# A change to a kernel

A Trainium2 kernel in raw Bass. Each change is traced through the code before it is run; then its result is given, and at the end why.

## The inputs

The reference program's inputs, by name, type and shape:

~~~text
x: float32 [2, 2048, 512]
ctx_1024: float32 [2, 77, 512]
L0_attn_W_in: float32 [1552, 512]
L0_attn_conv_w: float32 [1536, 4]
L0_attn_conv_b: float32 [1536]
L0_attn_A_param: float32 [16]
L0_attn_dt_bias: float32 [16]
L0_attn_W_out: float32 [512, 512]
L0_xattn_q_w: float32 [512, 512]
L0_xattn_q_b: float32 [512]
L0_xattn_k_w: float32 [512, 512]
L0_xattn_k_b: float32 [512]
L0_xattn_v_w: float32 [512, 512]
L0_xattn_v_b: float32 [512]
L0_xattn_o_w: float32 [512, 512]
L0_xattn_o_b: float32 [512]
L0_ffn_slot_query: float32 [1, 16, 512]
L0_ffn_d_Wq: float32 [512, 512]
L0_ffn_d_Wk: float32 [512, 512]
L0_ffn_d_Wv: float32 [512, 512]
L0_ffn_d_Wo: float32 [512, 512]
L0_ffn_d_bq: float32 [512]
L0_ffn_d_bk: float32 [512]
L0_ffn_d_bv: float32 [512]
L0_ffn_d_bo: float32 [512]
L0_ffn_c_Wq: float32 [512, 512]
L0_ffn_c_Wk: float32 [512, 512]
L0_ffn_c_Wv: float32 [512, 512]
L0_ffn_c_Wo: float32 [512, 512]
L0_ffn_c_bq: float32 [512]
L0_ffn_c_bk: float32 [512]
L0_ffn_c_bv: float32 [512]
L0_ffn_c_bo: float32 [512]
L0_ffn_e_ln_g: float32 [16, 512]
L0_ffn_e_ln_b: float32 [16, 512]
L0_ffn_e_W1: float32 [16, 512, 2048]
L0_ffn_e_b1: float32 [16, 2048]
L0_ffn_e_Wg: float32 [16, 512, 2048]
L0_ffn_e_bg: float32 [16, 2048]
L0_ffn_e_W2: float32 [16, 2048, 512]
L0_ffn_e_b2: float32 [16, 512]
~~~

## The kernel

This version passes the check below. Parts that the changes do not touch are left out, as marked.

~~~python
from contextlib import ExitStack
import concourse.bass as bass
import concourse.mybir as mybir
F32 = mybir.dt.float32
ALU = mybir.AluOpType
ACT = mybir.ActivationFunctionType
AX = mybir.AxisListType
P = 128
BATCH, SEQ, D = 2, 2048, 512
TOKENS = BATCH * SEQ
TILES = TOKENS // P
CHUNKS = SEQ // P
KC = D // P
HEADS = 16
HD = D // HEADS
HG = P // HD
GROUPS = HEADS // HG
# ... lines 18 to 21 left out
CTX = 77
SLOTS = 16
SROWS = HEADS * SLOTS
SM = SROWS // P
EXPERTS = 16
F = 2048
# ... lines 28 to 30 left out
KROWS = HG * CTX
PIECE = -(-KROWS // 3)
PIECES = [min(PIECE, KROWS - i * PIECE) for i in range(3)]
UNIT = 4096
UNITS = 6
FQ = F // 4
def broadcast(ap, shape):
    return ap.broadcast_to(shape)
# ... lines 39 to 48 left out
    def sb(self, name, shape):
        size = 1
        for n in shape[1:]:
            size *= n
        if self.arena is not None and self.used + size <= UNITS * UNIT:
            flat = self.arena[0:shape[0], self.used:self.used + size]
            self.used += size
            return shaped(flat, shape)
        return self.stack.enter_context(self.nc.sbuf_tensor(f"{self.tag}_{name}", shape, F32))
    def banks(self, n=8):
        return [self.stack.enter_context(self.nc.psum_tensor(f"{self.tag}_bank{i}", [P, 512], F32)) for i in range(n)]
    def sem(self, name):
        self.taken.append(self.nc.alloc_semaphore(f"{self.tag}_{name}"))
        return self.taken[-1]
    def sems(self, *names):
        return {n: self.sem(n) for n in names}
    def pair(self, name):
        return [self.sem(f"{name}{i}") for i in range(2)]
def shaped(flat, shape):
    names = "abcd"[:len(shape) - 1]
    dims = dict(zip(names, shape[1:]))
    return flat.rearrange(f"p ({' '.join(names)}) -> p {' '.join(names)}", **dims)
def wait_later(eng, sem, value):
    if not isinstance(value, int) or value > 0:
        eng.wait_ge(sem, value)
# ... lines 74 to 77 left out
        bias = st.sb("bias", [P, 1])
# ... lines 79 to 102 left out
        bk = st.sb("bk", [P, GROUPS])
# ... lines 104 to 107 left out
        bank = st.banks()
        s = st.sems("consts", "zeros", "small", "wdt_in", "ctx_in", "kw_in", "vw_in", "qw_in", "kT_in", "blk_used",
                    "dt_ready", "softplus", "dt_steps", "a_ready", "a_turned", "atok_ready", "cum_ready", "exp_ready",
                    "sums1", "sums2", "carry_steps", "norm_steps", "tables_ready", "k_ready", "v_ready", "vtok_ready",
                    "vbd_in", "q_ready", "sq_ready", "m1_ready", "kbias_ready", "kbd_done", "m1_done")
# ... lines 113 to 201 left out
                        last = nc.tensor.transpose(bank[6 + b][:, sub * P:(sub + 1) * P], arow[:, b, sub * P:(sub + 1) * P], hold["ident"][:])
# ... lines 203 to 276 left out
                        last = nc.vector.tensor_scalar(hold["kbd"][r, :, g, h, :],
                                                       bank[2 + g // 2][r, (g % 2) * 256:(g % 2) * 256 + BATCH * CTX].rearrange("p (b s) -> p b s", b=BATCH),
                                                       kb[r, g:g + 1], None, ALU.add)
# ... lines 280 to 300 left out
                    nc.vector.tensor_tensor(hold["rate"][:, b, :, :], pos[:, 0, :, :], rnorm[:, b, :, :], ALU.mult).then_inc(s["tables_ready"], 1)
# ... lines 302 to 313 left out
        last = nc.vector.bn_stats(stats[:, i, 0:6], x[i])
# ... lines 315 to 318 left out
        last = nc.vector.bn_aggr(stats[:, i, 6:8], stats[:, i, 0:6])
# ... lines 320 to 332 left out
        last = nc.vector.scalar_tensor_tensor(y, t, 1.5, y, ALU.add, ALU.mult)
        last.then_inc(sem, 1)
    dve.wait_ge(sem, first + LN_STEPS)
def layernorm(nc, dve, sem, first, x, stats, out):
    norm_factors(nc, dve, sem, first, x, stats)
    for i in range(len(x)):
        last = nc.vector.tensor_scalar(out[i], x[i], stats[:, i, 6:7], stats[:, i, 9:10], ALU.subtract, ALU.mult)
    return last
def mixer_weights(sp, io, hold, sem):
    for dst, src in ((hold["win"], io["WinT"][:, 0:CONV].rearrange("(k p) n -> p k n", p=P)), (hold["wout"], io["WoutT"].rearrange("(k p) n -> p k n", p=P)),
                     (hold["taps"], io["conv_w"]), (hold["convb"], io["conv_b"])):
        sp.dma_start(dst[:], src).then_inc(sem, 16)
MIXER_WEIGHTS = 4 * 16
def mixer_stage(nc, io, hold):
    with Stage(nc, "mix", hold["arena"]) as st:
# ... lines 348 to 358 left out
        rate = st.sb("rate", [P, BATCH, HEADS, HD])
# ... lines 360 to 362 left out
        stats = st.sb("stats", [P, BATCH, 12])
        x1 = [st.sb(f"x1_{i}", [P, BATCH, D]) for i in range(2)]
        bank = st.banks()
# ... lines 366 to 368 left out
        s = st.sems("zeros", "proj_done", "proj_out", "halo_done", "convC", "convB", "convX", "conv_tap", "conv_tapX",
                    "cbd_done", "b_turned", "btok_done", "x_turned", "xs_done", "scores_done", "scores_masked", "state_done",
                    "state_added", "y_done", "rate_done", "rate_turned", "rateT_done", "yT_done", "out_done", "res_done",
                    "ln_step", "x1_done")
# ... lines 373 to 376 left out
        def load_turned(sp, c, u):
            wait_later(sp, s["proj_done"], 3 * (c - 1))
            sp.dma_start(xT[u][:], io["xT"].rearrange("(k p) n -> p k n", p=P)[:, :, bass.ds(c * P, P)]).then_inc(xT_in[u], 16)
# ... lines 380 to 399 left out
                last = nc.tensor.transpose(BTURN[:, g * P:(g + 1) * P], conv[u][:, 4 + g, :], hold["ident"][:])
# ... lines 401 to 403 left out
                last = nc.tensor.transpose(XTURN[:, g * P:(g + 1) * P], conv[u][:, 8 + g, :], hold["ident"][:])
# ... lines 405 to 438 left out
                    last = nc.tensor.transpose(RATE[b][:, g * P:(g + 1) * P], rate[:, b, g * HG:(g + 1) * HG, :], hold["ident"][:])
# ... lines 440 to 553 left out
        with nc.Block() as block:
# ... lines 555 to 560 left out
                def step(c, u, half):
                    if ahead(c, 3):
                        load_turned(sp, c + 3, 1 - u)
                    if before(c, 2):
                        store(sp, c - 2, u)
                    if ahead(c, 1):
                        load_residual(sp, c + 1, 1 - u)
# ... lines 568 to 579 left out
                def step(c, u, half):
                    turn(pe, c, u)
                    score(pe, c, u, 0)
                    score(pe, c, u, 1)
                    add_to_state(pe, c)
                    score(pe, c, u, 2)
                    score(pe, c, u, 3)
                    weigh_steps(pe, c, u)
                    if ahead(c, 2):
                        project(pe, c + 2, u, half + 1, 0)
                    turn_rates(pe, c)
                    if ahead(c, 2):
                        project(pe, c + 2, u, half + 1, 1)
                        project(pe, c + 2, u, half + 1, 2)
                    project_out(pe, c)
                chunks(pe, step)
            @block.scalar
            def _(act):
# ... lines 598 to 606 left out
                def step(c, u, half):
                    take_b(act, c)
                    if ahead(c, 2):
                        take_projection(act, c + 2, u, 0)
                    take_rates(act, c)
                    if ahead(c, 2):
                        take_projection(act, c + 2, u, 1)
                        take_projection(act, c + 2, u, 2)
                    if ahead(c, 1):
                        spread_c(act, c + 1, 1 - u)
                    if ahead(c, 3):
                        pass_halo(act, c + 2, u)
                    if ahead(c, 1):
                        spread_rates(act, c + 1)
                chunks(act, step)
            @block.gpsimd
            def _(pool):
# ... lines 624 to 629 left out
                def step(c, u, half):
                    if ahead(c, 1):
                        convolve_x(pool, c + 1, 1 - u)
                chunks(pool, step)
            @block.vector
            def _(dve):
# ... lines 636 to 638 left out
                def step(c, u, half):
                    weigh_x(dve, c)
                    mask_scores(dve, c)
                    advance_state(dve, c)
                    if before(c, 1):
                        norm(dve, c - 1, 1 - u, half - 1 + u)
                    rate_outputs(dve, c)
                    if ahead(c, 1):
                        convolve(dve, c + 1, 1 - u)
# ... lines 648 to 662 stand in the diff
        wq = st.sb("wq", [P, KC, D])
# ... lines 664 to 678 left out
        stats = st.sb("stats", [P, 1, 12])
        x2 = [st.sb(f"x2_{i}", [P, D]) for i in range(2)]
        x2T = [st.sb(f"x2T{i}", [P, KC, P]) for i in range(2)]
# ... lines 682 to 689 left out
        bank = st.banks()
        SC, AV, TURN, OUT, SLOT, TOK = bank[0:3], bank[3], bank[4], bank[5], bank[6], bank[7]
# ... lines 692 to 698 left out
        HEADS_OF = [(i * SB, min((i + 1) * SB, HEADS)) for i in range(3)]
# ... lines 700 to 714 left out
                last = nc.tensor.transpose(TOK[:, k * P:(k + 1) * P], x1[u][:, k * P:(k + 1) * P], hold["ident"][:])
# ... lines 716 to 739 left out
                    last = nc.tensor.transpose(SC[i][0:w, g * P:(g + 1) * P], pr[:].rearrange("p h s -> p (h s)")[:, at:at + w], hold["ident"][:])
# ... lines 741 to 746 left out
                    last = nc.tensor.matmul(AV[:, g * P:(g + 1) * P], prT[0:w, i, g * P:(g + 1) * P], hold["vbd"][0:w, b, i, g, :],
                                            start=(i == 0), stop=(i == 2))
# ... lines 749 to 753 left out
                last = nc.tensor.transpose(TURN[:, k * P:(k + 1) * P], y[:, k * P:(k + 1) * P], hold["ident"][:])
# ... lines 755 to 765 left out
                last = nc.tensor.transpose(TURN[:, k * P:(k + 1) * P], x2[u][:, k * P:(k + 1) * P], hold["ident"][:])
# ... lines 767 to 779 left out
                last = nc.tensor.transpose(SLOT[:, SROWS + m * P:SROWS + (m + 1) * P], sp_pr[:, m, :], hold["ident"][:])
# ... lines 781 to 915 left out
        with nc.Block() as block:
            @block.sync
            def _(sp):
# ... lines 919 to 923 left out
                sp.dma_start(ob[:], broadcast(io["o_b"].rearrange("(o n) -> o n", o=1), [P, D])).then_inc(s["weights_in"], 16)
                def step(t, u, half, seq):
                    if ahead(t, 2):
                        load(sp, t + 2, u)
# ... lines 928 to 933 stand in the diff
                tiles(sp, step)
# ... lines 935 to 940 left out
            def _(pe):
# ... lines 942 to 947 left out
                def step(t, u, half, seq):
# ... lines 949 to 976 left out
            def _(act):
# ... lines 978 to 980 left out
                def step(t, u, half, seq):
                    take_probsT(act, t)
                    if before(t, 1):
                        take_x2T(act, t - 1, 1 - u, half - 1 + u)
                        slot_exponents(act, t - 1)
                    take_yT(act, t)
                    if before(t, 1):
                        take_slotsT(act, t - 1)
                    if ahead(t, 2):
                        take_x1T(act, t + 2)
                    if ahead(t, 1):
                        exponents(act, t + 1)
# ... lines 993 to 997 left out
            def _(dve):
# ... lines 999 to 1005 left out
                def step(t, u, half, seq):
# ... lines 1007 to 1029 left out
            def _(pool):
                pool.wait_ge(s["weights_in"], 4 * 16)
                add_bias(pool, 0, 0, 0)
                def step(t, u, half, seq):
                    if ahead(t, 1):
# ... lines 1035 to 1055 stand in the diff
        fold = st.sb("fold", [P, ROWS])
# ... lines 1057 to 1101 stand in the diff
            for i in range(4):
                last = nc.tensor.transpose(bank[2][:, i * P:(i + 1) * P], gu[:].rearrange("r (p i) -> r i p", i=4)[:, i, :], hold["ident"][:])
            last.then_inc(s["gu_turned"], 1)
            pe.wait_ge(s["guT_done"], e + 1)
# ... lines 1106 to 1119 stand in the diff
            nc.vector.tensor_tensor(pm[u][:], quarter[:], broadcast(pick[:, bass.ds(e, 1), :], [P, 4, ROWS]), ALU.mult).then_inc(s["hm_done"], 1)
        def combine_up(dve, e):
            dve.wait_ge(s["silu_done"], 2 * e + 2)
            wait_later(dve, s["gu_turned"], e)
            nc.vector.tensor_tensor(gu[:], up[:], gate[:], ALU.mult).then_inc(s["gu_done"], 1)
            dve.wait_ge(s["gu_turned"], e + 1)
            wait_later(dve, unit_used[5], e)
            nc.vector.tensor_copy(guT[:].rearrange("p i r -> p (i r)"), bank[2][:]).then_inc(s["guT_done"], 1)
        def activate(act, e):
            wait_later(act, s["gu_done"], e)
            for w, dst in ((0, up), (1, gate)):
                act.wait_ge(s["up_done"], 2 * e + w + 1)
                nc.scalar.activation(dst[:], bank[w][:], ACT.Silu).then_inc(s["silu_done"], 1)
        def experts(eng, body):
            for e in (0, 1):
                body(e, e)
            with eng.Fori(1, EXPERTS // 2 - 1) as i:
                for u in (0, 1):
                    body(2 * i + u, u)
            for e in (EXPERTS - 2, EXPERTS - 1):
                body(e, e % 2)
# ... lines 1141 to 1174 stand in the diff
                nc.gpsimd.affine_select(out=p4, in_=p4, compare_op=ALU.not_equal, fill=1.0, base=0,
                                        pattern=[[1, EXPERTS], [0, BATCH], [-1, SLOTS]], channel_multiplier=0).then_inc(s["consts"], 1)
                for q in range(4):
# ... lines 1178 to 1192 stand in the diff
                    for m in range(SM):
                        i = b * SM + m
                        pe.wait_ge(s["zn_done"], i + 1)
# ... lines 1196 to 1202 stand in the diff
                        last = nc.tensor.matmul(bank[4][:, g * P:(g + 1) * P], dwv[:, k, g * P:(g + 1) * P],
                                                znT[:, k, :, g * HG * SLOTS:(g + 1) * HG * SLOTS], start=(k == 0), stop=(k == KC - 1))
                last.then_inc(s["ao_done"], 1)
                pe.wait_ge(s["aoT_done"], 1)
                for g in range(GROUPS):
                    last = nc.tensor.matmul(bank[5][0:ROWS, :], aoT[:, g, :, :], dwo[:, g, :], start=(g == 0), stop=(g == GROUPS - 1))
# ... lines 1209 to 1231 stand in the diff
                    for g in range(GROUPS):
# ... lines 1233 to 1246 stand in the diff
                            last = nc.tensor.matmul(out[j * half:(j + 1) * half, :], vbd[:, 2 * m + j, b, :, :], cwo[:, 2 * m + j, :], start=True, stop=True)
                        last.then_inc(s["vo_done"], 1)
            @block.scalar
            def _(act):
                for i in range(BATCH * SM):
                    act.wait_ge(s["zn_turned"], i + 1)
# ... lines 1253 to 1261 stand in the diff
                                     ACT.Copy, scale=SCALE).then_inc(s["m2_out"], 1)
            @block.vector
            def _(dve):
                nc.vector.reciprocal(rsum[:], hold["sum"][:]).then_inc(s["rsum_done"], 1)
                dve.wait_ge(s["rsum_done"], 1)
# ... lines 1267 to 1292 stand in the diff
                dve.wait_ge(s["consts"], 6)
                masked(dve, 0, 0)
                def step(e, u):
                    if not (isinstance(e, int) and e == EXPERTS - 1):
                        masked(dve, e + 1, 1 - u)
# ... lines 1298 to 1330 stand in the diff
        den = st.sb("den", [P, T2 * HEADS])
        rden = [st.sb(f"rden{i}", [P, T2 * HEADS]) for i in range(2)]
        prT = [st.sb(f"prT{i}", [P, T2, SM, P]) for i in range(2)]
        xr = [st.sb(f"xr{i}", [P, T2, D]) for i in range(2)]
        stats = [st.sb(f"stats{i}", [P, T2, 12]) for i in range(2)]
        out = [st.sb(f"out{i}", [P, T2, D]) for i in range(2)]
# ... lines 1337 to 1353 stand in the diff
        def score(pe, i, u, half, b):
            pe.wait_ge(x2T_in[u], 16 * (half + 1))
# ... lines 1356 to 1362 stand in the diff
            pe.wait_ge(s["normed"], i + 1)
            wait_later(pe, s["prT_done"], i - 1)
            for j in range(T2):
                for m in range(SM):
                    at = (j * SM + m) * P
                    last = nc.tensor.transpose(bank[2 + u][:, at:at + P], pr[u][:, j, m * P:(m + 1) * P], hold["ident"][:])
# ... lines 1369 to 1374 left out
                    last = nc.tensor.matmul(bank[4 + 2 * u + j][:], prT[u][:, j, m, :], hold["vo"][:, b, m, :], start=(m == 0), stop=(m == SM - 1))
# ... lines 1376 to 1437 left out
        def ahead(i, n):
            return not isinstance(i, int) or i + n <= LAST
# ... lines 1440 to 1448 stand in the diff
                        load_turned(sp, i + 3, 1 - u)
                    if ahead(i, 1):
                        load_tokens(sp, i + 1, 1 - u)
                    if before(i, 1):
                        store(sp, i - 1, 1 - u)
# ... lines 1454 to 1458 left out
            def _(pe):
# ... lines 1460 to 1462 left out
                def step(i, u, half, seq):
                    if ahead(i, 2):
                        score(pe, i + 2, u, half + 1, seq(2))
                    project_out(pe, i, u, seq(0))
                    if ahead(i, 1):
                        turn(pe, i + 1, 1 - u)
                steps(pe, step)
            @block.scalar
            def _(act):
# ... lines 1472 to 1474 left out
                def step(i, u, half, seq):
                    if ahead(i, 2):
                        exponents(act, i + 2, u)
                    if ahead(i, 1):
                        take_turned(act, i + 1, 1 - u)
                    normalise(act, i, u, half)
                steps(act, step)
            @block.vector
            def _(dve):
# ... lines 1484 to 1486 left out
                def step(i, u, half, seq):
                    if ahead(i, 2):
                        take_scores(dve, i + 2, u, seq(2))
                    residual(dve, i, u, half)
                    if ahead(i, 2):
                        denominators(dve, i + 2, u)
                steps(dve, step)
            @block.gpsimd
            def _(pool):
# ... lines 1496 to 1498 left out
                def step(i, u, half, seq):
                    if ahead(i, 2):
                        softmax_shift(pool, i + 2, u)
                        softmax_norm(pool, i + 2, u)
                steps(pool, step)
def decoder_layer(nc, io):
    with Stage(nc, "all") as keep:
        ring = keep.sb("ring", [P, UNITS, UNIT])
        ring_in = [nc.alloc_semaphore(f"ring_in{i}") for i in range(UNITS)]
        hold = dict(
# ... lines 1509 to 1520 stand in the diff
            hold["kbd"] = att.sb("kbd", [P, BATCH, GROUPS, HG, CTX])
            hold["vbd"] = att.sb("vbd", [PIECE, BATCH, 3, GROUPS, P])
            hold["m1"] = att.sb("m1", [P, KC, SROWS])
            with Stage(nc, "mxw") as mxw:
                hold["win"] = mxw.sb("win", [P, KC, CONV])
# ... lines 1526 to 1539 stand in the diff
          "q_w": "L0_xattn_q_w", "q_b": "L0_xattn_q_b", "k_w": "L0_xattn_k_w", "k_b": "L0_xattn_k_b", "v_w": "L0_xattn_v_w",
          "v_b": "L0_xattn_v_b", "o_w": "L0_xattn_o_w", "o_b": "L0_xattn_o_b"}
# ... lines 1542 to 1544 left out
def kernel(**inputs):
# ... lines 1546 to 1555 left out
    slot = np.asarray(inputs["L0_ffn_slot_query"]).reshape(SLOTS, D)
# ... lines 1557 to 1564 left out
    io = {name: nc.dram_tensor(f"in_{name}", a.shape, F32, kind="ExternalInput").ap() for name, a in arrays.items()}
    io["out"] = nc.dram_tensor("out", [TOKENS, D], F32, kind="ExternalOutput").ap()
    io["x1"] = nc.dram_tensor("scratch_x1", [TOKENS, D], F32).ap()
    io["x2"] = nc.dram_tensor("scratch_x2", [TOKENS, D], F32).ap()
    io["x2T"] = nc.dram_tensor("scratch_x2T", [TOKENS, D], F32).ap()
# ... lines 1570 to 1572 left out
~~~

## The check

Each version is built for the chip and then run in the instruction-level simulator with its race detector on. The run must end, and the outputs must be finite and agree with the reference within bounds. A version can fail by a data race, a semaphore race, a deadlock, NaN or inf, wrong values, a read of memory that it has not written, or a refusal by the build. The simulator fills memory that was never written with NaN and refuses most reads of bytes that still belong to an earlier tile.

## Change 1, to the kernel above

~~~diff
--- before.py
+++ after.py
@@ -648,15 +648,15 @@
                 chunks(dve, step)
                 norm(dve, LAST, 1, CHUNKS // 2 - 1)
 def prefetch(sp, io, ring, ring_in, e, unit):
+    fetch_unit(sp, io, ring[:, unit, :], ring_in[unit], e, unit)
+def fetch_unit(sp, io, dst, arrived, e, unit):
     kind, half = unit // 2, unit % 2
     if kind < 2:
         src = (io["e_W1"], io["e_Wg"])[kind].rearrange("e (p k) f -> e p (k f)", p=P)[bass.ds(e, 1), :, half * UNIT:(half + 1) * UNIT]
-        dst = ring[:, unit, :]
-        sp.dma_start(dst, src.rearrange("o p f -> (o p) f")).then_inc(ring_in[unit], 16)
+        sp.dma_start(dst, src.rearrange("o p f -> (o p) f")).then_inc(arrived, 16)
     else:
         src = io["e_W2"].rearrange("e (q p s) n -> e p q (s n)", q=4, p=P)[bass.ds(e, 1), :, 2 * half:2 * half + 2, :]
-        dst = ring[:, unit, :].rearrange("p (q n) -> p q n", q=2)
-        sp.dma_start(dst, src.rearrange("o p q n -> (o p) q n")).then_inc(ring_in[unit], 16)
+        sp.dma_start(dst.rearrange("p (q n) -> p q n", q=2), src.rearrange("o p q n -> (o p) q n")).then_inc(arrived, 16)
 FIRST_UNITS = {1: (0, 1), CHUNKS - 2: (2, 3), CHUNKS: (4, 5)}
 def cross_stage(nc, io, hold, ring, ring_in):
     with Stage(nc, "crs") as st:
@@ -928,6 +928,9 @@
                     if before(t, 1):
                         store_x2(sp, t - 1, 1 - u)
                         store_x2T(sp, t - 1, 1 - u)
+                    if isinstance(t, int) and t == 2:
+                        for dst, src in ((hold["dwv"], io["d_Wv"]), (hold["dwo"], io["d_Wo"])):
+                            sp.dma_start(dst[:], src.rearrange("(k p) n -> p k n", p=P)).then_inc(hold["slot_w_in"], 16)
                     if isinstance(t, int) and t in FIRST_UNITS:
                         for unit in FIRST_UNITS[t]:
                             prefetch(sp, io, ring, ring_in, 0, unit)
@@ -1035,21 +1038,15 @@
                         add_bias(pool, t + 1, 1 - u, half + u)
                 tiles(pool, step)
 ROWS = BATCH * SLOTS
+EXTRA = 3
 def experts_stage(nc, io, hold, ring, ring_in):
     with Stage(nc, "exp") as st:
-        dwv = st.sb("dwv", [P, KC, D])
-        dwo = st.sb("dwo", [P, KC, D])
+        dwv, dwo = hold["dwv"], hold["dwo"]
         dbv = st.sb("dbv", [P, GROUPS])
-        dbo = st.sb("dbo", [ROWS, D])
-        slot = st.sb("slot", [ROWS, D])
-        ln_g = st.sb("ln_g", [ROWS, D])
-        ln_b = st.sb("ln_b", [ROWS, D])
-        b2 = st.sb("b2", [ROWS, D])
         rsum = st.sb("rsum", [P, BATCH, SM])
         znT = st.sb("znT", [P, KC, BATCH, SROWS])
         aoT = st.sb("aoT", [P, GROUPS, BATCH, SLOTS])
         o = st.sb("o", [ROWS, D])
-        h = st.sb("h", [ROWS, D])
         stats = st.sb("stats", [ROWS, 1, 12])
         hT = st.sb("hT", [P, KC, ROWS])
         pick = st.sb("pick", [P, EXPERTS, ROWS])
@@ -1057,45 +1054,65 @@
         hm = [st.sb(f"hm{i}", [P, KC, ROWS]) for i in range(2)]
         pm = [st.sb(f"pm{i}", [P, 4, ROWS]) for i in range(2)]
         quarter = st.sb("quarter", [P, 4, ROWS])
-        bias = st.sb("bias", [P, 2, FQ])
+        bias = [st.sb(f"bias{i}", [P, 2, FQ]) for i in range(2)]
         up = st.sb("up", [P, FQ])
         gate = st.sb("gate", [P, FQ])
         gu = st.sb("gu", [P, FQ])
         guT = st.sb("guT", [P, 4, P])
-        y4 = st.sb("y4", [P, D])
+        cbo = st.sb("cbo", [P, D])
+        cbqb = st.sb("cbqb", [P, GROUPS, P])
+        extra = [st.sb(f"extra{i}", [P, UNIT]) for i in range(EXTRA - 1)] + [hold["late"]]
+        slot, dbo, ln_g, b2 = up[0:ROWS, :], gate[0:ROWS, :], gu[0:ROWS, :], cbo[0:ROWS, :]
+        ln_b = guT[0:ROWS, :, :].rearrange("p i r -> p (i r)")
+        h = cbqb[0:ROWS, :, :].rearrange("p g r -> p (g r)")
         cwk, cwqT = dwv, dwo
         cwv = shaped(znT[:].rearrange("p k b r -> p (k b r)"), [P, KC, D])
         cwo = shaped(hold["z"][:].rearrange("p b m d -> p (b m d)"), [P, KC, D])
+        VO_BANKS = (4, 5, 7, 0)
         cbk = st.sb("cbk", [P, GROUPS])
         cbv = st.sb("cbv", [P, GROUPS])
         cbq = st.sb("cbq", [P, GROUPS])
-        cbo = st.sb("cbo", [P, D])
-        cbqb = st.sb("cbqb", [P, GROUPS, P])
-        oT = st.sb("oT", [P, KC, ROWS])
-        kbd = st.sb("kbd", [P, GROUPS, BATCH, HG, SLOTS])
-        vbd = st.sb("vbd", [P, GROUPS, BATCH, HG, SLOTS])
+        y4, k4, v4 = bias[0][:, 0, :], up, gate
+        oT = hT
+        kbd = shaped(gu[:], [P, GROUPS, BATCH, HG, SLOTS])
+        vbd = shaped(guT[:].rearrange("p i r -> p (i r)"), [P, GROUPS, BATCH, HG, SLOTS])
         bank = st.banks()
-        s = st.sems("slot_w_in", "rows_in", "comb_w_in", "zeros", "consts", "rsum_done", "zn_done", "zn_turned", "znT_done", "ao_done", "aoT_done",
+        slot_w_in = hold["slot_w_in"]
+        s = st.sems("dbv_in", "rows_in", "comb_w_in", "zeros", "consts", "rsum_done", "zn_done", "zn_turned", "znT_done", "ao_done", "aoT_done",
                     "wo_done", "o_step", "ln_step", "h_turned", "hT_done", "hm_done", "bias_in", "up_done", "silu_done", "gu_done",
-                    "gu_turned", "guT_done", "y4_done", "fold_done", "o_done", "o_turned", "oT_done",
-                    "k_done", "kbd_done", "v_done", "vbd_done", "qb_done", "m2_done", "m2_out", "kb_done", "vo_done", "vo_out")
+                    "gu_turned", "guT_done", "y4_done", "o_turned", "oT_done",
+                    "k4_done", "k4_out", "v4_done", "v4_out", "k_done", "kbd_done", "v_done", "vbd_done", "qb_done", "m2_done", "m2_out", "kb_done", "vo_done", "vo_out")
         unit_used = [st.sem(f"unit_used{i}") for i in range(UNITS)]
+        extra_in = [st.sem(f"extra_in{i}") for i in range(EXTRA)]
+        def uses(unit, e):
+            skipped = unit < EXTRA and not (isinstance(e, int) and e < 2)
+            return e - 1 if skipped else e
+        def unit_of(pe, e, unit):
+            if isinstance(e, int) and e == 1 and unit < EXTRA:
+                pe.wait_ge(extra_in[unit], 16)
+                return extra[unit][:]
+            pe.wait_ge(ring_in[unit], 16 * (uses(unit, e) + 1))
+            return ring[:, unit, :]
+        def release(last, e, unit):
+            if not (isinstance(e, int) and e == 1 and unit < EXTRA):
+                last.then_inc(unit_used[unit], 1)
         def expert(pe, e, u):
             pe.wait_ge(s["hm_done"], e + 1)
             wait_later(pe, s["silu_done"], 2 * e)
-            pe.wait_ge(s["bias_in"], 32 * (e + 1))
             for w in range(2):
                 for k in range(KC):
                     if k % 2 == 0:
-                        pe.wait_ge(ring_in[2 * w + k // 2], 16 * (e + 1))
+                        weights = unit_of(pe, e, 2 * w + k // 2)
                     for q in range(4):
                         at = (k % 2) * F + q * FQ
-                        last = nc.tensor.matmul(bank[w][q * ROWS:(q + 1) * ROWS, :], hm[u][:, k, :], ring[:, 2 * w + k // 2, at:at + FQ],
+                        last = nc.tensor.matmul(bank[w][q * ROWS:(q + 1) * ROWS, :], hm[u][:, k, :], weights[:, at:at + FQ],
                                                 start=(k == 0), stop=False)
                     if k % 2 == 1:
-                        last.then_inc(unit_used[2 * w + k // 2], 1)
+                        release(last, e, 2 * w + k // 2)
+                if w == 0:
+                    pe.wait_ge(s["bias_in"], 32 * (e + 1))
                 for q in range(4):
-                    last = nc.tensor.matmul(bank[w][q * ROWS:(q + 1) * ROWS, :], pm[u][:, q, :], bias[:, w, :], start=False, stop=True)
+                    last = nc.tensor.matmul(bank[w][q * ROWS:(q + 1) * ROWS, :], pm[u][:, q, :], bias[u][:, w, :], start=False, stop=True)
                 last.then_inc(s["up_done"], 1)
             pe.wait_ge(s["gu_done"], e + 1)
             wait_later(pe, s["guT_done"], e)
@@ -1106,14 +1123,14 @@
             first = isinstance(e, int) and e == 0
             final = isinstance(e, int) and e == EXPERTS - 1
             for half in range(2):
-                pe.wait_ge(ring_in[4 + half], 16 * (e + 1))
+                weights = unit_of(pe, e, 4 + half)
                 for i in range(4):
                     for j in range(2):
                         q = 2 * half + j
                         last = nc.tensor.matmul(bank[3][q * ROWS:(q + 1) * ROWS, :], guT[:, i, q * ROWS:(q + 1) * ROWS],
-                                                ring[:, 4 + half, (j * 4 + i) * D:(j * 4 + i + 1) * D],
+                                                weights[:, (j * 4 + i) * D:(j * 4 + i + 1) * D],
                                                 start=first and i == 0, stop=final and i == 3, skip_group_check=True)
-                last.then_inc(unit_used[4 + half], 1)
+                release(last, e, 4 + half)
         def masked(dve, e, u):
             wait_later(dve, s["up_done"], 2 * e - 2)
             nc.vector.tensor_tensor(hm[u][:], hT[:], broadcast(pick[:, bass.ds(e, 1), :], [P, KC, ROWS]), ALU.mult)
@@ -1141,34 +1158,41 @@
         with nc.Block() as block:
             @block.sync
             def _(sp):
-                for dst, src in ((dwv, io["d_Wv"]), (dwo, io["d_Wo"])):
-                    sp.dma_start(dst[:], src.rearrange("(k p) n -> p k n", p=P)).then_inc(s["slot_w_in"], 16)
-                sp.dma_start(dbv[:], io["d_bv"]).then_inc(s["slot_w_in"], 16)
-                sp.dma_start(dbo[:], broadcast(io["d_bo"].rearrange("(o n) -> o n", o=1), [ROWS, D])).then_inc(s["rows_in"], 16)
+                sp.dma_start(dbv[:], io["d_bv"]).then_inc(s["dbv_in"], 16)
+                sp.dma_start(dbo, broadcast(io["d_bo"].rearrange("(o n) -> o n", o=1), [ROWS, D])).then_inc(s["rows_in"], 16)
                 for dst, src in ((slot, io["slot"]), (ln_g, io["e_ln_g"]), (ln_b, io["e_ln_b"]), (b2, io["e_b2"])):
                     for b in range(BATCH):
                         sp.dma_start(dst[b * SLOTS:(b + 1) * SLOTS, :], src).then_inc(s["rows_in"], 16)
+                for unit in range(EXTRA):
+                    fetch_unit(sp, io, extra[unit][:], extra_in[unit], 1, unit)
                 def step(e, u):
                     if isinstance(e, int) and e == 0:
                         return
                     for unit in range(UNITS):
-                        sp.wait_ge(unit_used[unit], e)
+                        if isinstance(e, int) and e == 1 and unit < EXTRA:
+                            continue
+                        sp.wait_ge(unit_used[unit], uses(unit, e))
                         prefetch(sp, io, ring, ring_in, e, unit)
                     if isinstance(e, int) and e == 1:
-                        sp.wait_ge(s["wo_done"], 1)
+                        sp.wait_ge(s["o_step"], 5)
                         for dst, src in ((cwk, io["c_Wk"]), (cwqT, io["c_WqT"]), (cwv, io["c_Wv"]), (cwo, io["c_Wo"])):
                             sp.dma_start(dst[:], src.rearrange("(k p) n -> p k n", p=P)).then_inc(s["comb_w_in"], 16)
                         for dst, src in ((cbk, io["c_bk"]), (cbv, io["c_bv"]), (cbq, io["c_bq"]),
                                          (cbo, broadcast(io["c_bo"].rearrange("(o n) -> o n", o=1), [P, D]))):
                             sp.dma_start(dst[:], src).then_inc(s["comb_w_in"], 16)
                 experts(sp, step)
+                sp.wait_ge(unit_used[0], EXPERTS - 1)
+                fetch_turned(sp, io, hold, 0, 0)
+                fetch_turned(sp, io, hold, 1, 1)
+                fetch_tokens(sp, io, hold, 0, 0)
             @block.gpsimd
             def _(pool):
                 nc.gpsimd.memset(pick[:], 0.0).then_inc(s["zeros"], 1)
                 nc.gpsimd.memset(fold[:], 0.0).then_inc(s["zeros"], 1)
-                nc.gpsimd.memset(bias[:], 0.0).then_inc(s["zeros"], 1)
+                for i in range(2):
+                    nc.gpsimd.memset(bias[i][:], 0.0).then_inc(s["zeros"], 1)
                 nc.gpsimd.memset(quarter[:], 0.0).then_inc(s["zeros"], 1)
-                pool.wait_ge(s["zeros"], 4)
+                pool.wait_ge(s["zeros"], 5)
                 nc.gpsimd.affine_select(out=quarter[:], in_=quarter[:], compare_op=ALU.not_equal, fill=1.0, base=0,
                                         pattern=[[-1, 4], [0, ROWS]], channel_multiplier=1).then_inc(s["consts"], 1)
                 p4 = pick[:].rearrange("p e (b r) -> p e b r", b=BATCH)
@@ -1178,15 +1202,17 @@
                     nc.gpsimd.affine_select(out=fold[:], in_=fold[:], compare_op=ALU.not_equal, fill=1.0, base=-q * ROWS,
                                             pattern=[[-1, ROWS]], channel_multiplier=1).then_inc(s["consts"], 1)
                     pool.wait_ge(s["consts"], q + 3)
+                def step(e, u):
+                    wait_later(pool, s["up_done"], 2 * e - 2)
+                    for w, src in ((0, io["e_b1"]), (1, io["e_bg"])):
+                        pool.dma_start(bias[u][0:4, w, :], src.rearrange("e (q f) -> e q f", q=4)[bass.ds(e, 1), :, :].rearrange("o q f -> (o q) f")).then_inc(s["bias_in"], 16)
+                experts(pool, step)
+                pool.wait_ge(s["comb_w_in"], 8 * 16)
+                pool.wait_ge(s["hT_done"], 1)
+                nc.gpsimd.tensor_copy(cbqb[:], broadcast(cbq[:].unsqueeze(2), [P, GROUPS, P])).then_inc(s["qb_done"], 1)
+                pool.wait_ge(unit_used[5], EXPERTS)
                 nc.gpsimd.memset(kbd[:], 0.0).then_inc(s["zeros"], 1)
                 nc.gpsimd.memset(vbd[:], 0.0).then_inc(s["zeros"], 1)
-                def step(e, u):
-                    wait_later(pool, s["up_done"], 2 * e)
-                    for w, src in ((0, io["e_b1"]), (1, io["e_bg"])):
-                        pool.dma_start(bias[0:4, w, :], src.rearrange("e (q f) -> e q f", q=4)[bass.ds(e, 1), :, :].rearrange("o q f -> (o q) f")).then_inc(s["bias_in"], 16)
-                experts(pool, step)
-                pool.wait_ge(s["comb_w_in"], 8 * 16)
-                nc.gpsimd.tensor_copy(cbqb[:], broadcast(cbq[:].unsqueeze(2), [P, GROUPS, P])).then_inc(s["qb_done"], 1)
             @block.tensor
             def _(pe):
                 for b in range(BATCH):
@@ -1196,7 +1222,7 @@
                         for k in range(KC):
                             last = nc.tensor.transpose(bank[i][:, k * P:(k + 1) * P], hold["z"][:, b, m, k * P:(k + 1) * P], hold["ident"][:])
                         last.then_inc(s["zn_turned"], 1)
-                pe.wait_ge(s["slot_w_in"], 3 * 16)
+                pe.wait_ge(slot_w_in, 2 * 16)
                 pe.wait_ge(s["znT_done"], 4)
                 for g in range(GROUPS):
                     for k in range(KC):
@@ -1209,23 +1235,27 @@
                 last.then_inc(s["wo_done"], 1)
                 pe.wait_ge(s["o_step"], 4)
                 for k in range(KC):
-                    last = nc.tensor.transpose(bank[6][:, k * ROWS:(k + 1) * ROWS], h[:].rearrange("r (p k) -> r k p", k=KC)[:, k, :],
+                    last = nc.tensor.transpose(bank[6][:, k * ROWS:(k + 1) * ROWS], h.rearrange("r (p k) -> r k p", k=KC)[:, k, :],
                                                hold["ident"][0:ROWS, 0:ROWS])
                 last.then_inc(s["h_turned"], 1)
                 experts(pe, lambda e, u: expert(pe, e, u))
+                pe.wait_ge(s["o_step"], 5)
                 pe.wait_ge(s["y4_done"], 1)
-                nc.tensor.matmul(bank[4][0:ROWS, :], fold[:], y4[:], start=True, stop=True).then_inc(s["fold_done"], 1)
-                pe.wait_ge(s["o_done"], 1)
                 for k in range(KC):
-                    last = nc.tensor.transpose(bank[5][:, k * ROWS:(k + 1) * ROWS], o[:, k * P:(k + 1) * P], hold["ident"][0:ROWS, 0:ROWS])
+                    out = bank[5][:, k * ROWS:(k + 1) * ROWS]
+                    nc.tensor.matmul(out, o[:, k * P:(k + 1) * P], hold["ident"][0:ROWS, 0:ROWS], start=True, stop=False)
+                    last = nc.tensor.matmul(out, y4[:, k * P:(k + 1) * P], fold[:], start=False, stop=True)
                 last.then_inc(s["o_turned"], 1)
                 pe.wait_ge(s["comb_w_in"], 8 * 16)
                 pe.wait_ge(s["oT_done"], 1)
-                for w, bk, sem in ((cwk, bank[6], s["k_done"]), (cwv, bank[7], s["v_done"])):
+                for w, bk, sem in ((cwk, bank[6], s["k4_done"]), (cwv, bank[7], s["v4_done"])):
+                    for k in range(KC):
+                        last = nc.tensor.matmul(bk[k * ROWS:(k + 1) * ROWS, :], oT[:, k, :], w[:, k, :], start=True, stop=True)
+                    last.then_inc(sem, 1)
+                for src, bk, ready, sem in ((k4, bank[4], s["k4_out"], s["k_done"]), (v4, bank[5], s["v4_out"], s["v_done"])):
+                    pe.wait_ge(ready, 1)
                     for g in range(GROUPS):
-                        for k in range(KC):
-                            last = nc.tensor.matmul(bk[:, g * ROWS:(g + 1) * ROWS], w[:, k, g * P:(g + 1) * P], oT[:, k, :],
-                                                    start=(k == 0), stop=(k == KC - 1))
+                        last = nc.tensor.matmul(bk[:, g * ROWS:(g + 1) * ROWS], src[:, g * P:(g + 1) * P], fold[:], start=True, stop=True)
                     last.then_inc(sem, 1)
                 pe.wait_ge(s["kbd_done"], 1)
                 for k in range(KC):
@@ -1233,14 +1263,16 @@
                         last = nc.tensor.matmul(bank[k][:, g * P:(g + 1) * P], cwqT[:, g, k * P:(k + 1) * P], kbd[:, g, :, :, :], start=True, stop=True)
                     last.then_inc(s["m2_done"], 1)
                 pe.wait_ge(s["qb_done"], 1)
+                pe.wait_ge(s["k4_out"], 1)
                 for g in range(GROUPS):
                     last = nc.tensor.matmul(bank[6][:, g * P:(g + 1) * P], cbqb[:, g, :], kbd[:, g, :, :, :], start=True, stop=True)
                 last.then_inc(s["kb_done"], 1)
                 pe.wait_ge(s["vbd_done"], 1)
+                pe.wait_ge(s["v4_out"], 1)
                 half = HG * SLOTS
                 for b in range(BATCH):
                     for m in range(SM):
-                        out = bank[(4, 5, 7, 0)[b * SM + m]]
+                        out = bank[VO_BANKS[b * SM + m]]
                         if b * SM + m == 3:
                             pe.wait_ge(s["m2_out"], 1)
                         for j in range(2):
@@ -1253,9 +1285,11 @@
                     nc.scalar.activation(znT[:, :, i // SM, (i % SM) * P:(i % SM + 1) * P], bank[i][:].rearrange("p (k r) -> p k r", k=KC),
                                          ACT.Copy).then_inc(s["znT_done"], 1)
                 experts(act, lambda e, u: activate(act, e))
+                act.wait_ge(s["k4_done"], 1)
+                nc.scalar.activation(k4[:], bank[6][:], ACT.Copy).then_inc(s["k4_out"], 1)
                 for k in range(KC):
                     act.wait_ge(s["m2_done"], k + 1)
-                    nc.scalar.activation(hold["m2"][:, :, k, :, :].rearrange("p b g r -> p g b r"),
+                    nc.scalar.activation(hold["m2"][:, :, k, :].rearrange("p b (g r) -> p g b r", g=GROUPS),
                                          bank[k][:].rearrange("p (g b r) -> p g b r", g=GROUPS, b=BATCH), ACT.Copy).then_inc(s["m2_out"], 1)
                 act.wait_ge(s["kb_done"], 1)
                 nc.scalar.activation(hold["kb2"][:].rearrange("p b g r -> p g b r"), bank[6][:].rearrange("p (g b r) -> p g b r", g=GROUPS, b=BATCH),
@@ -1267,26 +1301,26 @@
                 for b in range(BATCH):
                     for m in range(SM):
                         nc.vector.tensor_scalar(hold["z"][:, b, m, :], hold["z"][:, b, m, :], rsum[:, b, m:m + 1], None, ALU.mult).then_inc(s["zn_done"], 1)
-                dve.wait_ge(s["slot_w_in"], 3 * 16)
+                dve.wait_ge(s["rows_in"], 9 * 16)
+                nc.vector.tensor_tensor(slot, slot, dbo, ALU.add).then_inc(s["o_step"], 1)
+                dve.wait_ge(s["dbv_in"], 16)
                 dve.wait_ge(s["ao_done"], 1)
-                for g in range(GROUPS):
-                    for hh in range(HG):
-                        r = slice(hh * HD, (hh + 1) * HD)
-                        src = bank[4][r, g * P:(g + 1) * P].rearrange("p (b h q) -> p b h q", b=BATCH, h=HG)[:, :, hh, :]
-                        last = nc.vector.tensor_scalar(aoT[r, g, :, :], src, dbv[r, g:g + 1], None, ALU.add)
+                for hh in range(HG):
+                    r = slice(hh * HD, (hh + 1) * HD)
+                    src = bank[4][r, :].rearrange("p (gb h q) -> p gb h q", h=HG, q=SLOTS)[:, :, hh, :].rearrange("p (g b) q -> p g b q", g=GROUPS)
+                    last = nc.vector.tensor_tensor(aoT[r, :, :, :], src,
+                                                   broadcast(dbv[r, :].unsqueeze(2).unsqueeze(3), [HD, GROUPS, BATCH, SLOTS]), ALU.add)
                 last.then_inc(s["aoT_done"], 1)
-                dve.wait_ge(s["rows_in"], 9 * 16)
-                nc.vector.tensor_tensor(slot[:], slot[:], dbo[:], ALU.add).then_inc(s["o_step"], 1)
                 dve.wait_ge(s["o_step"], 1)
                 dve.wait_ge(s["wo_done"], 1)
-                nc.vector.tensor_tensor(o[:], bank[5][0:ROWS, :], slot[:], ALU.add).then_inc(s["o_step"], 1)
+                nc.vector.tensor_tensor(o[:], bank[5][0:ROWS, :], slot, ALU.add).then_inc(s["o_step"], 1)
                 dve.wait_ge(s["o_step"], 2)
-                layernorm(nc, dve, s["ln_step"], 0, [o[:]], stats, [h[:]]).then_inc(s["ln_step"], 1)
+                layernorm(nc, dve, s["ln_step"], 0, [o[:]], stats, [h]).then_inc(s["ln_step"], 1)
                 dve.wait_ge(s["ln_step"], LN_STEPS + 1)
-                nc.vector.tensor_tensor(h[:], h[:], ln_g[:], ALU.mult).then_inc(s["o_step"], 1)
+                nc.vector.tensor_tensor(h, h, ln_g, ALU.mult).then_inc(s["o_step"], 1)
                 dve.wait_ge(s["o_step"], 3)
-                nc.vector.tensor_tensor(h[:], h[:], ln_b[:], ALU.add).then_inc(s["o_step"], 1)
-                nc.vector.tensor_tensor(o[:], o[:], b2[:], ALU.add).then_inc(s["o_step"], 1)
+                nc.vector.tensor_tensor(h, h, ln_b, ALU.add).then_inc(s["o_step"], 1)
+                nc.vector.tensor_tensor(o[:], o[:], b2, ALU.add).then_inc(s["o_step"], 1)
                 dve.wait_ge(s["h_turned"], 1)
                 nc.vector.tensor_copy(hT[:].rearrange("p k r -> p (k r)"), bank[6][:, 0:KC * ROWS]).then_inc(s["hT_done"], 1)
                 dve.wait_ge(s["hT_done"], 1)
@@ -1298,33 +1332,36 @@
                     combine_up(dve, e)
                 experts(dve, step)
                 dve.wait_ge(unit_used[5], EXPERTS)
-                nc.vector.tensor_copy(y4[:], bank[3][:]).then_inc(s["y4_done"], 1)
-                dve.wait_ge(s["fold_done"], 1)
-                dve.wait_ge(s["o_step"], 5)
-                nc.vector.tensor_tensor(o[:], bank[4][0:ROWS, :], o[:], ALU.add).then_inc(s["o_done"], 1)
+                nc.vector.tensor_copy(y4, bank[3][:]).then_inc(s["y4_done"], 1)
                 dve.wait_ge(s["o_turned"], 1)
+                dve.wait_ge(s["hm_done"], EXPERTS)
                 nc.vector.tensor_copy(oT[:].rearrange("p k r -> p (k r)"), bank[5][:, 0:KC * ROWS]).then_inc(s["oT_done"], 1)
+                dve.wait_ge(s["v4_done"], 1)
+                nc.vector.tensor_copy(v4[:], bank[7][:]).then_inc(s["v4_out"], 1)
                 dve.wait_ge(s["comb_w_in"], 8 * 16)
-                dve.wait_ge(s["zeros"], 6)
-                for src, dst, bias_, ready, done in ((bank[6], kbd, cbk, s["k_done"], s["kbd_done"]), (bank[7], vbd, cbv, s["v_done"], s["vbd_done"])):
+                dve.wait_ge(s["zeros"], 7)
+                for src, dst, bias_, ready, done in ((bank[4], kbd, cbk, s["k_done"], s["kbd_done"]), (bank[5], vbd, cbv, s["v_done"], s["vbd_done"])):
                     dve.wait_ge(ready, 1)
-                    for g in range(GROUPS):
-                        for hh in range(HG):
-                            r = slice(hh * HD, (hh + 1) * HD)
-                            last = nc.vector.tensor_scalar(dst[r, g, :, hh, :], src[r, g * ROWS:(g + 1) * ROWS].rearrange("p (b q) -> p b q", b=BATCH),
-                                                           bias_[r, g:g + 1], None, ALU.add)
+                    for hh in range(HG):
+                        r = slice(hh * HD, (hh + 1) * HD)
+                        last = nc.vector.tensor_tensor(dst[r, :, :, hh, :], src[r, 0:GROUPS * ROWS].rearrange("p (g b q) -> p g b q", g=GROUPS, b=BATCH),
+                                                       broadcast(bias_[r, :].unsqueeze(2).unsqueeze(3), [HD, GROUPS, BATCH, SLOTS]), ALU.add)
                     last.then_inc(done, 1)
                 for i in range(BATCH * SM):
                     dve.wait_ge(s["vo_done"], i + 1)
-                    nc.vector.scalar_tensor_tensor(hold["vo"][:, i // SM, i % SM, :], cbo[:], 1.0 / HEADS, bank[(4, 5, 7, 0)[i]][:],
+                    nc.vector.scalar_tensor_tensor(hold["vo"][:, i // SM, i % SM, :], cbo[:], 1.0 / HEADS, bank[VO_BANKS[i]][:],
                                                    ALU.mult, ALU.add).then_inc(s["vo_out"], 1)
+T2 = 2
+def fetch_turned(sp, io, hold, i, u):
+    sp.dma_start(hold["x2T"][u][:].rearrange("p t k n -> p t (k n)"),
+                 io["x2T"].rearrange("(t p) n -> p t n", p=P)[:, bass.ds(i * T2, T2), :]).then_inc(hold["x2T_in"][u], 16)
+def fetch_tokens(sp, io, hold, i, u):
+    sp.dma_start(hold["x2"][u][:], io["x2"].rearrange("(t p) n -> p t n", p=P)[:, bass.ds(i * T2, T2), :]).then_inc(hold["x2_in"][u], 16)
 def combine_stage(nc, io, hold):
     with Stage(nc, "cmb") as st:
-        T2 = 2
         STEPS = TILES // T2
         PER_SEQ = STEPS // BATCH
-        x2T = [st.sb(f"x2T{i}", [P, T2, KC, P]) for i in range(2)]
-        x2 = [st.sb(f"x2_{i}", [P, T2, D]) for i in range(2)]
+        x2T, x2, x2T_in, x2_in = hold["x2T"], hold["x2"], hold["x2T_in"], hold["x2_in"]
         sc = [st.sb(f"sc{i}", [P, T2, SROWS]) for i in range(2)]
         pr = [st.sb(f"pr{i}", [P, T2, SROWS]) for i in range(2)]
         top = [st.sb(f"top{i}", [P, T2 * HEADS]) for i in range(2)]
@@ -1337,17 +1374,15 @@
         bank = st.banks()
         s = st.sems("sc_done", "sc_out", "top_done", "shifted", "exp_done", "den_done", "rden_done", "normed", "pr_turned", "prT_done",
                     "o_done", "res_done", "ln_step", "stats_done", "out_done")
-        x2T_in, x2_in, stored = st.pair("x2T_in"), st.pair("x2_in"), st.pair("stored")
+        stored = st.pair("stored")
         LAST = STEPS - 1
-        x2T_v = io["x2T"].rearrange("(t p) n -> p t n", p=P)
-        x2_v = io["x2"].rearrange("(t p) n -> p t n", p=P)
         out_v = io["out"].rearrange("(t p) n -> p t n", p=P)
         def load_turned(sp, i, u):
             wait_later(sp, s["sc_done"], i - 1)
-            sp.dma_start(x2T[u][:].rearrange("p t k n -> p t (k n)"), x2T_v[:, bass.ds(i * T2, T2), :]).then_inc(x2T_in[u], 16)
+            fetch_turned(sp, io, hold, i, u)
         def load_tokens(sp, i, u):
             wait_later(sp, s["res_done"], i - 1)
-            sp.dma_start(x2[u][:], x2_v[:, bass.ds(i * T2, T2), :]).then_inc(x2_in[u], 16)
+            fetch_tokens(sp, io, hold, i, u)
         def store(sp, i, u):
             sp.wait_ge(s["out_done"], i + 1)
             sp.dma_start(out_v[:, bass.ds(i * T2, T2), :], out[u][:]).then_inc(stored[u], 16)
@@ -1356,7 +1391,7 @@
             wait_later(pe, s["sc_out"], i - 1)
             for j in range(T2):
                 for k in range(KC):
-                    last = nc.tensor.matmul(bank[u][:, j * SROWS:(j + 1) * SROWS], x2T[u][:, j, k, :], hold["m2"][:, b, k, :, :],
+                    last = nc.tensor.matmul(bank[u][:, j * SROWS:(j + 1) * SROWS], x2T[u][:, j, k, :], hold["m2"][:, b, k, :],
                                             start=(k == 0), stop=(k == KC - 1))
             last.then_inc(s["sc_done"], 1)
         def turn(pe, i, u):
@@ -1440,9 +1475,6 @@
         with nc.Block() as block:
             @block.sync
             def _(sp):
-                load_turned(sp, 0, 0)
-                load_turned(sp, 1, 1)
-                load_tokens(sp, 0, 0)
                 load_turned(sp, 2, 0)
                 def step(i, u, half, seq):
                     if ahead(i, 3):
@@ -1509,12 +1541,13 @@
             arena=ring[:].rearrange("p u n -> p (u n)"),
             ident=keep.sb("ident", [P, P]),
             tri=keep.sb("tri", [P, P]),
-            decay=keep.sb("decay", [P, CHUNKS, HEADS]),
-            rate=keep.sb("rate", [P, BATCH, CHUNKS, HEADS]),
             kbias=keep.sb("kbias", [P, SM]),
             top=keep.sb("top", [P, BATCH, SM]),
             sum=keep.sb("sum", [P, BATCH, SM]),
             z=keep.sb("z", [P, BATCH, SM, D]),
+            dwv=keep.sb("dwv", [P, KC, D]),
+            dwo=keep.sb("dwo", [P, KC, D]),
+            slot_w_in=nc.alloc_semaphore("slot_w_in"),
         )
         with Stage(nc, "att") as att:
             hold["mask"] = att.sb("mask", [P, CTX])
@@ -1526,14 +1559,24 @@
                 hold["wout"] = mxw.sb("wout", [P, KC, D])
                 hold["taps"] = mxw.sb("taps", [P, CT, TAPS])
                 hold["convb"] = mxw.sb("convb", [P, CT])
+                hold["decay"] = mxw.sb("decay", [P, CHUNKS, HEADS])
+                hold["rate"] = mxw.sb("rate", [P, BATCH, CHUNKS, HEADS])
                 hold["mixer_in"] = mxw.sem("mixer_in")
                 tables_stage(nc, io, hold)
                 mixer_stage(nc, io, hold)
             cross_stage(nc, io, hold, ring, ring_in)
         with Stage(nc, "slt") as slt:
-            hold["m2"] = slt.sb("m2", [P, BATCH, KC, GROUPS, HG * SLOTS])
+            late = slt.sb("late", [P, UNIT])
+            n = BATCH * KC * SROWS
+            hold["late"] = late
+            hold["m2"] = shaped(late[:, 0:n], [P, BATCH, KC, SROWS])
+            hold["vo"] = shaped(late[:, n:n + BATCH * SM * D], [P, BATCH, SM, D])
             hold["kb2"] = slt.sb("kb2", [P, BATCH, GROUPS, HG * SLOTS])
-            hold["vo"] = slt.sb("vo", [P, BATCH, SM, D])
+            free = ring[:, 0, :]
+            n = T2 * D
+            hold["x2T"] = [shaped(free[:, i * n:(i + 1) * n], [P, T2, KC, P]) for i in range(2)]
+            hold["x2"] = [shaped(free[:, (2 + i) * n:(3 + i) * n], [P, T2, D]) for i in range(2)]
+            hold["x2T_in"], hold["x2_in"] = slt.pair("x2T_in"), slt.pair("x2_in")
             experts_stage(nc, io, hold, ring, ring_in)
             combine_stage(nc, io, hold)
 INPUTS = {"conv_w": "L0_attn_conv_w", "conv_b": "L0_attn_conv_b", "A_param": "L0_attn_A_param", "dt_bias": "L0_attn_dt_bias",
~~~

### Trace

1. Hunks in order.
- `prefetch` becomes a wrapper of `fetch_unit(sp, io, dst, arrived, e, unit)`.
- `cross_stage` at `t == 2` loads `hold["dwv"]` and `hold["dwo"]`, `slot_w_in` +32.
- `experts_stage` buffers: `bias` becomes a pair, `extra` holds three unit buffers, and the row buffers alias `up`, `gate`, `gu`, `guT`, `cbo`, `cbqb`. `y4`, `k4`, `v4`, `oT`, `kbd`, `vbd` also become aliases.
- `uses`, `unit_of`, `release` count ring units, with expert 1 reading units 0 to 2 from `extra`.
- The `bias_in` wait moves after the first weights, and `pm` multiplies `bias[u]`.
- Sync: extra fetches, skipped ring fetches, `o_step` 5 in place of `wo_done`, and combine prefetches into ring unit 0.
- Pool: five memsets, bias DMAs gated by `2 * e - 2`, late `kbd`/`vbd` memsets.
- Tensor, scalar and vector: fold merged into the transpose of `o`, and k and v computed in two steps through `k4`/`v4`.
- Combine: tokens and semaphores come from `hold`; `m2`, `vo` share `late`; `decay`, `rate` move to `mxw`.

2. `fetch_unit`: `dst` is `[P, 4096]`; W2 views it as `q=2`, n=2048. It equals the old access, and the semaphore is passed in. Same effect.

3. Does `t == 2` ever arrive as an int? `tiles` is left out. `FIRST_UNITS` shows only that 1, 14 and 16 are looked up the same way. If 2 fell inside a runtime loop, `pe.wait_ge(slot_w_in, 2 * 16)` would never pass. The printed lines do not settle this.

4. Ring counts. Unit 0, e=0: `uses`=0, wait `ring_in` 16, release makes `unit_used` 1. e=1: `extra_in[0]` 16, no release. e=2: sync waits `uses(0,2)`=1, prefetches, and `ring_in` becomes 32; the tensor side waits 16*(1+1)=32. e=8: sync waits 7, with releases from 0 and 2 to 7, which is 7. e=15: sync waits 14, tensor waits 240. After e=15 the total is 15, so `sp.wait_ge(unit_used[0], EXPERTS - 1)` means the last unit 0 read is over. Unit 3 has no skip: e=1 waits 1 and tensor waits 32. The counts agree.

5. Combine prefetch: n = 2*512 = 1024, four slices of 1024 fill unit 0's 4096 exactly. `x2T_in[0]` has 16 from step 0, and `load_turned(sp, 2, 0)` later adds 16 behind `sc_done` 1. The score wait `16 * (half + 1)` matches.

6. `late`: `m2` is 2*4*256 = 2048 and `vo` 2*2*512 = 2048, together 4096. Expert 1 reads unit 2 there; `m2` and `vo` are written behind `m2_done` and `vo_done`, which the tensor engine raises after all experts. Ordered.

7. Row aliases. `slot` in `up` and `dbo` in `gate` are last read before `o_step` 2; scalar first writes `up` after `up_done`, which follows `hm_done` from the vector engine. `ln_g` in `gu` and `ln_b` in `guT` are read before the vector engine's own first writes there. `b2` in `cbo` is read by the step that brings `o_step` to 5, and sync waits `o_step` 5 before loading `c_bo`. `h` in `cbqb` is read by the transposes; pool writes `cbqb` after `hT_done`, which follows `h_turned`. These close.

8. Late aliases. `kbd` (gu) and `vbd` (guT) are cleared after `unit_used[5]` 16, expert 15's last matmul. `zeros` is 1+1+2+1 = 5, then 7, matching the vector wait. `y4` overwrites `bias[0][:, 0, :]` after the same 16, later than expert 14's read. `oT` overwrites `hT` after `hm_done` 16. `dwv`, `dwo`, `znT` and `z` are all consumed before `o_step` 2, so the `o_step` 5 gate covers the combine weights.

9. Folds and banks. `bank[5]` gets o transposed plus y4 folded, each k group closed before the next start. `bank[6]` rows k*32 hold the four partials, and `fold` sums them into `bank[4]`; v does the same from `bank[7]` into `bank[5]`, after `oT_done`. `bank[6]` is rewritten only after `k4_out`, `bank[7]` only after `v4_out`, and `bank[0]` for the fourth product waits `m2_out` 1. Each new vector bias add has one PSUM input and one SBUF input starting at the same partition as its output. Reads are ordered.

10. Bias DMAs, the change of gate. Old: `wait_later(pool, s["up_done"], 2 * e)`, so expert e's pair was issued only once expert e-1 had consumed its pair; just one pair was in flight. New: `2 * e - 2`. At e=0 the value is -2 and at e=1 it is 0, so neither waits. Pool issues four DMAs in a row, all `.then_inc(s["bias_in"], 16)`: two into `bias[0]`, two into `bias[1]`.

11. Buffer reuse there: e=2 waits `up_done` 2, after expert 0 read `bias[0]`. e=8 waits 14, after expert 6. The buffers themselves are protected against being overwritten early.

12. Can `pe.wait_ge(s["bias_in"], 32 * (e + 1))` be met by other increments? For e=0 it waits 32, while up to 64 may come from the four DMAs in flight. The Trainium skill's DMA page states that two DMAs through the same engine are not ordered in completion, and that transfers sharing one semaphore can fill each other's count; it asks for one semaphore per in-flight slot. Expert 1's DMAs contributing part of the 32 would let the tensor engine read `bias[0]` before its rows have landed.

13. Does any other wait keep expert 1's pair back? Pool has only the skipped waits between the two bodies, and sync does not issue these transfers. Nothing. In the middle, expert 7's pair is issued at `up_done` 12; the tensor engine may still be waiting at 32*7 = 224 for expert 6's pair, and 7's increments can count toward 224. At e=15 the pair is issued at `up_done` 28, while expert 14 can still wait for 480. The flaw spans the whole loop.

14. Contrast: `ring_in` has one semaphore per unit and each refill waits for `unit_used`, so one transfer per semaphore is in flight. `extra_in` is per unit too, and `rows_in` and `comb_w_in` are waited on only at their full totals, 144 and 128. Only `bias_in` gained a partial wait with later increments outstanding.

15. Weighing. The shared `bias_in` is present from expert 0 and rests on printed lines; a detector following increments should report that different DMAs can satisfy the wait. The accompanying possible early read of `bias[0]` is the same fault seen as a data race. The unseen `tiles` leaves a smaller chance of a deadlock. The forecast is a semaphore race on `bias_in`.

Verdict before the run: it fails with a semaphore race (chance of passing: 8 in 100).

### Result

The version failed with a semaphore race.

~~~text
SemaphoreRace: PE (I-7660) waits for semaphore $128 exp_bias_in >= 32, which can be met by Pool (I-7541) (incremented it to 16), Pool (I-7542) (incremented it to 32) and also by Pool (I-7543) (incremented it to 48), Pool (I-7544) (incremented it to 64): on hardware the wait may pass after either.
~~~

## Trying a fix

Step 12 found this fault. PE I-7660 waits for `exp_bias_in` >= 32; Pool I-7541 and I-7542 reach 32 with expert 0's pair, while I-7543 and I-7544, expert 1's pair, raise the same semaphore to 64. Each `bias` buffer needs its own semaphore.

~~~diff
--- before.py
+++ after.py
@@ -1080,7 +1080,8 @@
         slot_w_in = hold["slot_w_in"]
         s = st.sems("dbv_in", "rows_in", "comb_w_in", "zeros", "consts", "rsum_done", "zn_done", "zn_turned", "znT_done", "ao_done", "aoT_done",
-                    "wo_done", "o_step", "ln_step", "h_turned", "hT_done", "hm_done", "bias_in", "up_done", "silu_done", "gu_done",
+                    "wo_done", "o_step", "ln_step", "h_turned", "hT_done", "hm_done", "up_done", "silu_done", "gu_done",
                     "gu_turned", "guT_done", "y4_done", "o_turned", "oT_done",
                     "k4_done", "k4_out", "v4_done", "v4_out", "k_done", "kbd_done", "v_done", "vbd_done", "qb_done", "m2_done", "m2_out", "kb_done", "vo_done", "vo_out")
+        bias_in = st.pair("bias_in")
         unit_used = [st.sem(f"unit_used{i}") for i in range(UNITS)]
         extra_in = [st.sem(f"extra_in{i}") for i in range(EXTRA)]
@@ -1111,5 +1112,5 @@
                         release(last, e, 2 * w + k // 2)
                 if w == 0:
-                    pe.wait_ge(s["bias_in"], 32 * (e + 1))
+                    pe.wait_ge(bias_in[u], 16 * (e - u + 2))
                 for q in range(4):
                     last = nc.tensor.matmul(bank[w][q * ROWS:(q + 1) * ROWS, :], pm[u][:, q, :], bias[u][:, w, :], start=False, stop=True)
@@ -1206,5 +1207,5 @@
                     wait_later(pool, s["up_done"], 2 * e - 2)
                     for w, src in ((0, io["e_b1"]), (1, io["e_bg"])):
-                        pool.dma_start(bias[u][0:4, w, :], src.rearrange("e (q f) -> e q f", q=4)[bass.ds(e, 1), :, :].rearrange("o q f -> (o q) f")).then_inc(s["bias_in"], 16)
+                        pool.dma_start(bias[u][0:4, w, :], src.rearrange("e (q f) -> e q f", q=4)[bass.ds(e, 1), :, :].rearrange("o q f -> (o q) f")).then_inc(bias_in[u], 16)
                 experts(pool, step)
                 pool.wait_ge(s["comb_w_in"], 8 * 16)
~~~

Each parity gains 32 per expert, so experts 0 and 1 wait for 32, 2 and 3 for 64, 14 and 15 for 256. The next pair on a semaphore waits for `up_done` 2e + 2, raised after expert e's bias wait, so it cannot fill that count. One more semaphore is taken, and `e - u + 2` must build on a loop value. The unseen `tiles` and the many aliases could still hide a second fault, but a pass is likely. Chance of passing: 85 in 100.

The patched version passed the check.

The run confirms that the patched version passes the check; it was not run on a chip. The patch cures the fault: a wait on `bias_in[u]` can be met only by the pair for `bias[u]`. The gate `2 * e - 2` and both buffers stay, so two pairs may still be in flight. It costs one more semaphore, and no other printed place needs the same repair.

## Why change 1 failed

The deciding rule is on the DMA page of the Trainium skill: the engines of a transfer finish independently, so a later transfer can fill an earlier one's count on a shared semaphore. Before the change, `wait_later(pool, s["up_done"], 2 * e)` issued a pair only after the previous expert's `bias_in` wait had passed. By that page a chip could be harmed: the bias matmuls could read `bias[0]` before its rows land.

The trace in hindsight. The forecast was right. Step 12 decided it, with the values -2 and 0 and the four DMAs of step 10. Step 11's buffer check holds: `bias[0]` is not refilled before expert 0 has read it.

Step 13 also holds in its middle trip: `up_done` 12 follows expert 5, so expert 7's pair can be issued while the wait for 224 is open; likewise 28 and 480 for expert 14.

Steps 3 and 15 left a deadlock open because `tiles` is left out. The patched version keeps that load and its wait and passes, which settles the doubt for the simulator.

To carry over. When a buffer fed by DMA is doubled and the issue gate is loosened by one trip, check whether a partial wait on their shared semaphore can be met by the next trip's transfers. If it can, giving each slot its own semaphore and counting per slot keeps both pairs in flight, provided that a slot's next transfers are issued only after the wait on its semaphore has passed.
